# A change to a kernel

A Trainium2 kernel in raw Bass. Each change is traced through the code before it is run; then its result is given, and at the end why.

## The inputs

From the reference program:

~~~python
kernel_name = 'mk_gnn_preln_d4_gnn_r8_d6eeb2'
~~~

The reference program's inputs, by name, type and shape:

~~~text
x: float32 [1250, 512]
src: int32 [21250]
dst: int32 [21250]
edge_attr_128: float32 [21250, 128]
edge_weight: float32 [21250]
edge_weight1: float32 [21250, 1]
L0_gnn_W_self: float32 [512, 512]
L0_gnn_W_neigh: float32 [512, 512]
L0_gnn_bias: float32 [512]
L0_gnn_gamma: float32 [512]
L0_gnn_beta: float32 [512]
L1_gnn_W1: float32 [512, 256]
L1_gnn_b1: float32 [256]
L1_gnn_W2: float32 [256, 512]
L1_gnn_b2: float32 [512]
L2_gnn_W1: float32 [512, 640]
L2_gnn_b1: float32 [512]
L2_gnn_W2: float32 [512, 512]
L2_gnn_b2: float32 [512]
L2_gnn_W_ih: float32 [1536, 512]
L2_gnn_W_hh: float32 [1536, 512]
L2_gnn_b_ih: float32 [1536]
L2_gnn_b_hh: float32 [1536]
L2_gnn_gamma: float32 [512]
L2_gnn_beta: float32 [512]
L2_gnn_run_mean: float32 [512]
L2_gnn_run_var: float32 [512]
L3_gnn_W: float32 [512, 512]
L3_gnn_b: float32 [512]
~~~

## The kernel

This version passes the check below. Parts that the changes do not touch are left out, as marked.

~~~python
from contextlib import ExitStack
import concourse.bass as bass
from concourse import mybir
ACT = mybir.ActivationFunctionType
ALU = mybir.AluOpType
AX = mybir.AxisListType
F32 = mybir.dt.float32
F32R = mybir.dt.float32r
BF16 = mybir.dt.bfloat16
I32 = mybir.dt.int32
N = 1250
E = 21250
D = 512
HID = 256
NB = 10
# ... lines 16 to 21 left out
LB = 125
LT = 18
# ... lines 24 to 27 left out
class Engine:
    def __init__(self, sem):
        self.sem, self.n, self.ops, self.seen = sem, 0, [], {}
    def wait(self, *after):
        for t in after:
            if t is None:
                continue
            if isinstance(t, list):
                self.wait(*t)
                continue
            sem, value = t
            if self.seen.get(sem.name, 0) < value:
                self.seen[sem.name] = value
                self.ops.append(lambda e, sem=sem, value=value: e.wait_ge(sem, value))
    def do(self, fn, *after):
        self.wait(*after)
        self.n += 1
        self.ops.append(lambda e: fn(e).then_inc(self.sem, 1))
        return (self.sem, self.n)
    def quiet(self, fn, *after):
        self.wait(*after)
        self.ops.append(fn)
    def last(self):
        return (self.sem, self.n)
    def flag(self, cell, *after):
        self.wait(*after)
        def fn(e):
            self.reg = e.alloc_register("flag_" + self.sem.name)
            e.reg_load(self.reg, cell)
        self.ops.append(fn)
    def note(self):
        self.n += 1
        self.ops.append(lambda e: e.sem_inc(self.sem, 1))
        return (self.sem, self.n)
# ... lines 62 to 69 left out
class Slot:
    def __init__(self, sem):
        self.sem, self.n = sem, 0
    def load(self, eng, out, in_, *after):
        eng.wait(*after)
        self.n += 16
        eng.ops.append(lambda e: e.dma_start(out, in_).then_inc(self.sem, 16))
        return (self.sem, self.n)
def rows(b):
    return 128 if b < NB - 1 else N - 128 * (NB - 1)
def got(e, sem, n):
    e.wait_ge(sem, n)
    e.sem_inc(sem, -n)
def chain_ops(e, sem, *fns):
    for fn in fns:
        fn(e).then_inc(sem, 1)
        got(e, sem, 1)
def weave(*gens):
    gens = list(gens)
    while gens:
        for g in list(gens):
            if next(g, gens) is gens:
                gens.remove(g)
def gnn(nc, io, out):
    ctx = ExitStack()
    sem = lambda name: ctx.enter_context(nc.semaphore(name))
    BASE = 16512
    def sb(name, shape, dt, off):
        return nc.alloc_sbuf_tensor_at(name, shape, dt, offset=BASE + off)
    slots = {}
    def slot(name):
        if name not in slots:
            slots[name] = Slot(sem("d_" + name))
        return slots[name]
    pe, act, dve, pool, sp = (Engine(sem(n)) for n in ("s_pe", "s_act", "s_dve", "s_pool", "s_sp"))
    off = 0
    def const(name, shape, dt):
        nonlocal off
# ... lines 108 to 126 left out
    P_WP = off
    WP = const("wp", [128, 6, 320], BF16)
    SIDX = const("sidx", [128, 180], I32)
    SDL = const("sdl", [128, 180], BF16)
# ... lines 131 to 154 left out
    P_X = 19552
    assert off <= P_X, off
    P_LO = P_X + 20480
    P_HI = P_LO + 51200
    P_Y = P_HI + 51200
    P_W = P_Y + 20480
    P_H = P_W + 23296
# ... lines 162 to 165 left out
    WSN = [[sb(f"wsn{m}{p}", [128, 4, D], F32R, P_LO + 8192 * (2 * m + p)) for p in range(2)] for m in range(2)]
    WRAW = [sb(f"wraw{m}", [128, 4, D], F32, P_LO + 32768 + 8192 * m) for m in range(2)]
    BROW = sb("brow", [128, D], F32, P_LO + 49152)
    AW = sb("AW", [128, NB, NB, 128], F32, P_LO)
# ... lines 170 to 177 left out
    LR = sb("LR", [128, NB, 2 * ROW], I32, P_W)
    LASTF = sb("lastf", [128, NB], F32, P_W + 1376)
    TH = sb("th", [128, NW + 10], F32, P_W + 1440)
    CMP = sb("cmp", [128, NB, NW + 10], BF16, P_W + 2752)
# ... lines 182 to 186 left out
    W1S = [sb(f"w1s{p}", [128, NB, 128], F32, P_W + 5120 * p) for p in range(2)]
    OH = [sb(f"oh{p}", [128, 128, 4], BF16, P_W + 10240 + 3264 * p) for p in range(4)]
    RR = [sb(f"rr{p}", [128, 40, 7, 4], BF16, P_W + 10240 + 3264 * p + 1024) for p in range(4)]
    H = [sb(f"h{p}", [128, D], F32, P_H + 2048 * p) for p in range(2)]
    HT = [[sb(f"ht{s}{p}", [128, 4, 128], F32R, P_H + 4096 + 4096 * s + 2048 * p) for p in range(2)] for s in range(2)]
    XR = [sb(f"xr{i}", [128, D], F32, P_T + 2048 * i) for i in range(3)]
    W1RAW = sb("w1raw", [128, 4, HID], F32, P_Y + 16384)
    W1P = [sb(f"w1p{p}", [128, 4, HID], F32R, P_W1 + 4096 * p) for p in range(2)]
    Y = [sb(f"y{p}", [128, NB, HID], F32R, P_Y + 10240 * p) for p in range(2)]
    AHI = sb("AHI", [128, NB, NB, 128], F32R, P_HI)
    ALO = sb("ALO", [128, NB, NB, 128], F32R, P_LO)
    X1S = [sb(f"x1s{p}", [128, NB, HID], F32R, P_W + 10240 * p) for p in range(2)]
    JUNK = sb("junk", [128, D], F32, P_W + 20480)
    T1 = [sb(f"t1{i}", [128, HID], F32, P_T + 1024 * i) for i in range(2)]
    XF = [sb(f"xf{i}", [128, HID], F32, P_T + 2048 + 1024 * i) for i in range(2)]
    B2R = sb("b2r", [128, D], F32, P_T + 4096)
    W2RAW = sb("w2raw", [128, 2, D], F32, P_H)
    W2P = [sb(f"w2p{p}", [128, 2, D], F32R, P_H + 4096 + 4096 * p) for p in range(2)]
    AG = [[sb(f"ag{s}{p}", [128, 2, D], F32R, P_Y + 8192 * s + 4096 * p) for p in range(2)] for s in range(2)]
    T2 = [GAM, BET]
    HTF = [sb("htf0", [128, NB, 4, 128], F32R, P_LO), sb("htf1", [128, NB, 4, 128], F32R, P_HI)]
    VARAW = sb("varaw", [128, 4, D], F32, P_W1)
    VBRAW = sb("vbraw", [128, D], F32, P_T + 2048)
    V1R = sb("v1r", [128, D], F32, P_T)
    VA = [sb(f"va{p}", [128, 4, D], F32R, P_LO + 20480 + 8192 * p) for p in range(2)]
    VB = [sb(f"vb{p}", [128, D], F32R, P_LO + 36864 + 2048 * p) for p in range(2)]
    PB = [sb(f"pb{i}", [128, D], F32, P_W + 2048 * i) for i in range(2)]
# ... lines 214 to 221 stand in the diff
    V2 = [sb(f"v2{p}", [128, 4, D], F32R, P_HI + 20480 + 8192 * p) for p in range(2)]
    TS = [sb(f"ts{i}", [128, D], F32, P_HI + 36864 + 2048 * i) for i in range(2)]
    TT = [sb(f"tt{p}", [128, 4, 256], F32R, P_HI + 40960 + 4096 * p) for p in range(2)]
    DKS = sb("dks", [65, 1280], F32, P_HI + 40960)
    B2S = sb("b2s", [65, D], F32, P_HI + 46080)
    AGT = [sb("agt0", [128, 4, 1280], F32R, P_Y), sb("agt1", [128, 4, 1280], F32R, P_X)]
    DK = sb("dk", [65, 1280], F32R, P_GAM)
    B2K = sb("b2k", [65, D], F32R, P_WP + 1536)
    IO_S = sb("io_s", [128, LB + 1, 6], BF16, P_WP)
    PVR = sb("pvr", [40, 128], F32, P_OC)
    PV = sb("pv", [128, 40], F32, P_OC + 640)
    PK = sb("pk", [128, 20], F32, P_OC + 800)
    GW_ = [[sb("gw00", [128, 2, 4, 384], F32R, P_LO + 32768), sb("gw01", [128, 2, 4, 384], F32R, P_W)],
           [sb("gw10", [128, 2, 4, 384], F32R, P_HI + 20480), sb("gw11", [128, 2, 4, 384], F32R, P_HI + 32768)]]
    X3 = sb("x3", [128, NB, D], F32, P_W + 12288)
    gb = [P_W1 + 2048 * i for i in range(4)] + [P_T + 2048 * i for i in range(3)] + [P_LO + 45056 + 2048 * i for i in range(3)]
    GB = [[sb(f"gb{i}{n}", [128, D], F32, gb[5 * i + n]) for n in range(5)] for i in range(2)]
    W3RAW = sb("w3raw", [128, 4, D], F32, P_LO + 20480)
    W3 = [sb("w30", [128, 4, D], F32R, P_LO + 32768), sb("w31", [128, 4, D], F32R, P_W)]
    G3 = [sb("g30", [128, NB, D], F32R, P_X), sb("g31", [128, NB, D], F32R, P_Y)]
    A1R = [sb(f"a1r{i}", [128, NB, 128], F32, P_LO + 5120 * i) for i in range(2)]
    A1 = [[sb(f"a1{i}0", [128, NB, 128], F32R, P_LO + 10240 + 5120 * i), sb(f"a1{i}1", [128, NB, 128], F32R, P_HI + 5120 * i)] for i in range(2)]
# ... lines 244 to 247 left out
    def bank(b, n=1):
        return PS[:, 512 * b:512 * (b + n)]
    imprecise = dict(allow_small_or_imprecise_dtypes=True)
    pool.do(lambda e: e.iota(TH[:, 0:NW], [[4, NW]], base=0, channel_multiplier=0, **imprecise))
    c_th = pool.do(lambda e: e.iota(TH[:, NW:], [[LB, 10]], base=0, channel_multiplier=0, **imprecise))
    for t in MV:
        pool.do(lambda e, t=t: e.memset(t[:, :, :], 1.0))
    for t in VC + VD:
        pool.do(lambda e, t=t: e.memset(t[:, :], 1.0))
    for t in (ONE_B, ONE_F, DR):
        pool.do(lambda e, t=t: e.memset(t[:, :], 1.0))
# ... lines 259 to 262 left out
    c_id = pool.do(lambda e: e.tensor_scalar(IDENT[:, :], IDI[:, :], 0.0, None, op0=ALU.is_equal), c_idi)
# ... lines 264 to 266 left out
    c_io = pool.do(lambda e: e.iota(TBASE[:, :], [[LB, 10], [0, LT]], base=62, channel_multiplier=0, **imprecise))
# ... lines 268 to 271 left out
    def load_x(eng, b):
        l_x[b] = slot(f"x{b}").load(eng, X[:rows(b), b, :], io["x"][128 * b:128 * b + rows(b), :])
    def load_w(eng, m, k):
        src = io["L0_wsT" if m == 0 else "L0_wnT"]
        l_w[m][k] = slot(f"w{m}{k}").load(eng, WRAW[m][:, k, :], src[128 * k:128 * (k + 1), :])
    load_x(sp, 0)
    l_lr = slot("lr").load(act, LR[:125, :, :], ei17.rearrange("(p i) c -> p i c", i=NB))
# ... lines 279 to 282 left out
    for b in range(2, NB):
        load_x(sp, b)
        if b == 2:
            l_br = slot("brow").load(sp, BROW[:, :], io["L0_bias"].partition_broadcast(128))
# ... lines 287 to 331 left out
    weave(ln0_stats((0,)), row_starts())
    t_cmp = t_cmp[0]
    t_h, t_tr, t_hth, t_htl, t_sg, t_s, t_gh, t_gl = ({} for _ in range(8))
    t_wh = [[None] * 4, [None] * 4]
    t_wl = [[None] * 4, [None] * 4]
    def wsplit(m, k):
        t_wh[m][k] = act.do(lambda e: e.activation(WSN[m][0][:, k, :], WRAW[m][:, k, :], ACT.Copy), l_w[m][k])
        t_wl[m][k] = dve.do(lambda e: e.tensor_tensor(WSN[m][1][:, k, :], WRAW[m][:, k, :], WSN[m][0][:, k, :].bitcast(F32), ALU.subtract), t_wh[m][k])
    def norm_relu(l, b, src, scale, *after):
        n = rows(b)
        h = (H3 if l == 4 else H)[b % 2]
        t_h[l, b] = act.do(lambda e: e.activation(h[:n, :], src, ACT.Relu, bias=NMR[l][:n, b:b + 1], scale=scale[:n, :]), *after)
    def trans(l, b, ps, *after):
        n = rows(b)
        h = (H3 if l == 4 else H)[b % 2]
        for k in range(4):
# ... lines 348 to 350 left out
            else:
                t_tr[l, b] = pe.do(fn)
    def ht_hi(l, b, ps, hi, *after):
        n = rows(b)
        src = ps.rearrange("p (k n) -> p k n", k=4)[:, :, :n]
        t_hth[l, b] = act.do(lambda e: e.activation(hi[:, :, :n], src, ACT.Copy), t_tr[l, b], *after)
    def ht_lo(l, b, ps, hi, lo, *after):
        n = rows(b)
        src = ps.rearrange("p (k n) -> p k n", k=4)[:, :, :n]
        t_htl[l, b] = dve.do(lambda e: e.tensor_tensor(lo[:, :, :n], src, hi[:, :, :n].bitcast(F32), ALU.subtract), t_hth[l, b], *after)
    def sg(b):
        n = rows(b)
        hi, lo = HT[b % 2]
        banks = (bank(2 + b % 2), bank(4 + b % 2))
        mm = [(m, w, k, p) for k in range(4) for p, w in ((0, 0), (0, 1), (1, 0)) for m in range(2)]
        for j, (m, w, k, p) in enumerate(mm):
            f = lambda e, m=m, w=w, k=k, p=p: e.matmul(banks[m][:n, :], HT[b % 2][p][:, k, :n], WSN[m][w][:, k, :],
                                                       start=(k == 0 and p == w == 0), stop=(k == 3 and p == 1))
            pe.wait((t_htl if p else t_hth)[0, b], (t_wl if w else t_wh)[m][k])
            if j == 0:
                pe.wait(t_s.get(b - 2), t_gh.get(b - 2), t_gl.get(b - 2))
# ... lines 372 to 375 left out
    def sg_evac(b):
        n = rows(b)
        s, g = bank(2 + b % 2), bank(4 + b % 2)
        t_gh[b] = act.do(lambda e: e.activation(G[0][:n, b, :], g[:n, :], ACT.Copy), t_sg[b])
        t_s[b] = dve.do(lambda e: e.tensor_tensor(X[:n, b, :], s[:n, :], BROW[:n, :], ALU.add), t_sg[b], l_br, t_h[0, b])
        t_gl[b] = dve.do(lambda e: e.tensor_tensor(G[1][:n, b, :], g[:n, :], G[0][:n, b, :].bitcast(F32), ALU.subtract), t_gh[b])
# ... lines 382 to 387 left out
        fn = lambda e, i=i: e.matmul(bank(6)[:1, 8:18], ONE_B[:125, :], CMP[:125, i, NW:], start=(i == 0), stop=(i == NB - 1))
# ... lines 389 to 394 left out
        dve.do(lambda e, j=j: e.tensor_scalar(IDX[:125, j, 0:2], bank(6)[:125, 0:2], float(N - TR), float(j), ALU.min, ALU.add), t_cnt)
# ... lines 396 to 400 left out
    for g in range(3):
        for t, src, lst, name in ((GI, ei17, l_gi, "gi"), (GF, ef17, l_gf, "gf")):
            s = slot(f"{name}{g}")
            pool.wait(t_idx)
            for j in range(TR):
                s.n += 16
                pool.ops.append(lambda e, g=g, j=j, t=t, src=src, s=s: e.indirect_dma_start(
                    t[:GN[g], g, j, :], None, src, bass.IndirectOffsetOnAxis(ap=IDX[:GN[g], j, g:g + 1], axis=0)).then_inc(s.sem, 16))
            lst[g] = (s.sem, s.n)
    sp.wait(t_offs)
    s_mi = slot("mi")
    for b in range(NB):
        h, r = divmod(b, 5)
        s_mi.n += 32
        def fn(e, b=b, h=h, r=r):
            v = e.value_load(OFFS[0:1, b:b + 1], min_val=0, max_val=E - LCAP)
            for a in range(2):
                e.dma_start(MI[LT * r:LT * (r + 1), h, a, :], io["sd"][a:a + 1, bass.ds(v, LCAP)].rearrange("a (j p) -> (a j) p", p=128)).then_inc(s_mi.sem, 16)
        sp.ops.append(fn)
    l_mi = (s_mi.sem, s_mi.n)
# ... lines 421 to 459 left out
        ps = bank(6 + g % 2)
# ... lines 461 to 470 left out
        ps = bank(6 + g % 2)
# ... lines 472 to 486 left out
    t_c2 = {}
# ... lines 488 to 498 left out
        ps = bank(7)
# ... lines 500 to 569 left out
    q_ld, q_oh, q_mm, q_ev, q_cs, q_sum, q_st, q_nx, q_v, q_dr, q_dt, q_ns, q_w, q_fx, q_gi, q_z, q_ts = (
        sem("q_" + n) for n in ("ld", "oh", "mm", "ev", "cs", "sum", "st", "nx", "v", "dr", "dt", "ns", "w", "fx", "gi", "z", "ts"))
# ... lines 572 to 579 left out
    SB = sb("sb", [128, 1], F32, P_LO + 11392)
# ... lines 581 to 591 left out
    def general1_sp(e):
        for m in range(3):
            with e.Fori(0, NB) as i:
                with e.Fori(0, SN) as t:
                    got(e, q_mm, 1)
                    for a in range(2):
                        e.dma_start(SDI[:, a, 0:1], io["sd"][a:a + 1, bass.ds(t * SE, SE)].rearrange("a (e o) -> (a e) o", o=1)).then_inc(q_ld, 16)
                    if m:
                        e.dma_start(SWT[:, 0:1], io["wf"][m - 1:m, bass.ds(t * SE, SE)].rearrange("a (e o) -> (a e) o", o=1)).then_inc(q_ld, 16)
# ... lines 601 to 605 left out
                if m == 0:
                    e.dma_start(nsd[bass.ds(i * 128, 128), :], SX[:, :]).then_inc(q_dr, 16)
                else:
                    e.dma_start(amat[m - 1, bass.ds(i * 128, 128), :], SA[:, :, :].rearrange("p q d -> p (q d)")).then_inc(q_dr, 16)
                if m < 2:
                    e.dma_start(degd[m:m + 1, bass.ds(i * 128, 128)], SROW[:, :]).then_inc(q_dr, 16)
# ... lines 612 to 624 left out
    def general1_dve(e):
# ... lines 626 to 628 left out
        for m in range(3):
            chain_ops(e, q_v, lambda e: e.memset(SB[:, :], 0.0))
            with e.Fori(0, NB):
                e.memset(SQ[:, :, :], 0.0).then_inc(q_oh, 1)
                with e.Fori(0, SN):
# ... lines 634 to 644 left out
                    e.tensor_tensor(SQ[:, :, :], SM[:, :].unsqueeze(2).to_broadcast([SE, NB, 128]),
                                    SR[:, :].unsqueeze(1).to_broadcast([SE, NB, 128]), ALU.mult).then_inc(q_oh, 1)
# ... lines 647 to 709 left out
    for b in range(NB):
# ... lines 711 to 713 left out
        if b + 1 < NB:
            hi, lo = HT[(b + 1) % 2]
# ... lines 716 to 759 left out
    def build(i, k):
        x, w0, nw = batch(i, k)
        o, r = OH[x % 4], RR[x % 4]
        ps = pair(x)[:, 512 * (x % 2):512 * (x % 2 + 1)]
        pe.wait(t_oh[x], t_ev.get(x - 4 + (x + 1) % 2))
        if x == 0:
            pe.wait(t_gh[9], t_gl[9], t_gh[8], t_gl[8])
        if x == 2:
            pe.wait(t_c2["flag"], t_codes[2], t_deg["l"])
# ... lines 769 to 783 left out
        for m, (dst, after) in enumerate(((C[i % 2][:, :, :], [t_prw.get(i - 2)]),
                                          (AW[:, i, :, :], [t_sg[NB - 1], t_s[NB - 1], t_ms9]),
                                          (W1S[i % 2][:, :, :], [l_st.get(i - 2), t_cmp, t_cnt]))):
# ... lines 787 to 796 left out
    def selfloop(i):
        n = rows(i)
        pool.wait(t_all[i])
# ... lines 800 to 806 left out
    def product(i, part):
        n = rows(i)
        ps = bank(2 + i % 2)
        mm = [(q, p) for q in range(NB) for p in range(2)]
        for j in range((0, 7, 14)[part], (7, 14, 20)[part]):
# ... lines 812 to 814 left out
            if j == 0:
                pe.wait(t_all[i], t_s[8], t_s[9], t_gh[9], t_gl[9], t_pr.get(i - 2))
# ... lines 817 to 849 left out
    def y_prod(j):
        n = rows(j)
        ps = bank(1)[:n, 0:HID]
        hi, lo = HT[j % 2]
        mm = [(k, a, w) for k in range(4) for a, w in ((0, 0), (0, 1), (1, 0))]
        for x, (k, a, w) in enumerate(mm):
            fn = lambda e, k=k, a=a, w=w, x=x: e.matmul(ps, HT[j % 2][a][:, k, :n], W1P[w][:, k, :], start=(x == 0), stop=(x == 11))
            pe.wait((t_htl if a else t_hth)[2, j], t_w1)
            if x == 0:
                pe.wait(t_yh.get(j - 1), t_yl.get(j - 1))
# ... lines 860 to 939 left out
    t_p1, t_xf, t_xh, t_xl, t_p2, t_agh, t_agl, t_w2, t_t2, t_ss, t_x2, t_hadd, t_p, t_pb = ({} for _ in range(14))
# ... lines 941 to 945 left out
    def prod1(d):
        n = rows(d)
        ps = bank(2 + d % 2)[:n, 0:HID]
        mm = [(q, a, w) for q in range(NB) for a, w in ((0, 0), (0, 1), (1, 0))]
        for x, (q, a, w) in enumerate(mm):
            kk = rows(q)
            fn = lambda e, q=q, a=a, w=w, kk=kk, x=x: e.matmul(ps, (AHI, ALO)[a][:kk, d, q, :n], Y[w][:kk, q, :], start=(x == 0), stop=(x == len(mm) - 1))
            if x == 0:
                pe.wait(t_ah[d], t_al[d], t_yh[9], t_yl[9], t_yh[8], t_yl[8], t_pr[8], t_pr[9], t_xf.get(d - 2))
# ... lines 955 to 969 left out
    for d in range(NB):
# ... lines 971 to 975 left out
        weave(*work)
        work = []
    weave(conv1(NB - 1))
    l_v1 = slot("v1r").load(sp, V1R[:, :], io["L2_b1"].partition_broadcast(128), t_xl[9], t_xl[8])
    l_vb = slot("vbraw").load(sp, VBRAW[:, :], io["L2_W1T"][D:D + 128, :], t_xl[9], t_xl[8])
    CH = [(0, 4), (4, 4), (8, 2)]
    def prod2(c):
        b0, nb = CH[c]
        for f in range(2):
            ps = bank(4 + 2 * (c % 2) + f)[:, 0:128 * nb]
            mm = [(q, a, w) for q in range(NB) for a, w in ((0, 0), (1, 0), (0, 1))]
            for x, (q, a, w) in enumerate(mm):
# ... lines 988 to 990 left out
                if x == 0:
                    pe.wait(t_xl[9], t_agl.get((c - 2, f)), t_ev[max(t_ev)])
                if x < len(mm) - 1:
                    pe.quiet(fn)
                else:
                    t_p2[c, f] = pe.do(fn)
    def prod2_evac(c):
        b0, nb = CH[c]
        for f in range(2):
            ps = bank(4 + 2 * (c % 2) + f)[:, 0:128 * nb]
            hi, lo = AG[c % 2]
            t_agh[c, f] = act.do(lambda e, f=f, ps=ps: e.activation(hi[:, f, 0:128 * nb], ps, ACT.Copy), t_p2[c, f], t_p1[9], t_w2.get(3) if c == 2 else None)
            t_agl[c, f] = dve.do(lambda e, f=f, ps=ps: e.tensor_tensor(lo[:, f, 0:128 * nb], ps, hi[:, f, 0:128 * nb].bitcast(F32), ALU.subtract), t_agh[c, f])
            yield
    def w2prod(b):
        n = rows(b)
        c = b // 4
        ps = bank(2 + b % 2)[:n, :]
        j = 128 * (b % 4)
        mm = [(f, a, w) for f in range(2) for a, w in ((0, 0), (0, 1), (1, 0))]
        for x, (f, a, w) in enumerate(mm):
            fn = lambda e, f=f, a=a, w=w, x=x: e.matmul(ps, AG[c % 2][a][:, f, j:j + n], W2P[w][:, f, :], start=(x == 0), stop=(x == 5))
            pe.wait(t_agh[c, f], t_agl[c, f], t_w2p)
            if x == 0:
                pe.wait(t_t2.get(b - 2), t_xf[9], t_xf[8])
            if x < 5:
                pe.quiet(fn)
            else:
                t_w2[b] = pe.do(fn)
    def conv2(b):
        n = rows(b)
        t_t2[b] = dve.do(lambda e: e.scalar_tensor_tensor(T2[b % 2][:n, :], bank(2 + b % 2)[:n, :], DINV[:n, b:b + 1], B2R[:n, :], ALU.mult, ALU.add),
                         t_w2[b], l_b2, t_x2.get(b - 2), t_ss.get(b - 2), t_x1[9], t_xb[9])
# ... lines 1024 to 1045 left out
    pd = nc.dram_tensor("p_scratch", [N, D], F32).ap()
    xhd = nc.dram_tensor("xh_scratch", [N, D], F32).ap()
    l_pd, l_xh = {}, {}
    def add_h(b):
        n = rows(b)
        t_hadd[b] = pool.do(lambda e: e.tensor_tensor(X[:n, b, :], X[:n, b, :], H[b % 2][:n, :], ALU.add), t_h[3, b], t_x2[b])
        l_xh[b] = slot("xh").load(sp, xhd[128 * b:128 * b + n, :], X[:n, b, :], t_hadd[b])
    def p_prod(b):
        n = rows(b)
        ps = bank(6 + b % 2)[:n, :]
        mm = [(k, a, w) for k in range(4) for a, w in ((0, 0), (0, 1), (1, 0))]
        for x, (k, a, w) in enumerate(mm):
            fn = lambda e, k=k, a=a, w=w, x=x: e.matmul(ps, HTF[a][:, b, k, :n], VA[w][:, k, :], start=(x == 0), stop=(x == 11))
            pe.wait((t_htl if a else t_hth)[3, b], t_va[w][k])
            if x == 0:
                pe.wait(t_pb.get(b - 2), t_agl[1, 0], t_agl[1, 1])
            if x < 11:
                pe.quiet(fn)
            else:
                t_p[b] = pe.do(fn)
    def p_evac(b):
        n = rows(b)
        t_pb[b] = dve.do(lambda e: e.tensor_tensor(PB[b % 2][:n, :], bank(6 + b % 2)[:n, :], V1R[:n, :], ALU.add), t_p[b], l_v1, l_pd.get(b - 2), t_p2[2, 0], t_p2[2, 1])
        yield
        l_pd[b] = slot(f"pd{b % 2}").load(sp, pd[128 * b:128 * b + n, :], PB[b % 2][:n, :], t_pb[b])
    prod2(0)
    weave(prod2_evac(0))
# ... lines 1073 to 1075 left out
    for k in range(4):
        t_va[0].append(act.do(lambda e, k=k: e.activation(VA[0][:, k, :], VARAW[:, k, :], ACT.Copy), l_va, t_p2[1, 0], t_p2[1, 1]))
        t_va[1].append(pool.do(lambda e, k=k: e.tensor_tensor(VA[1][:, k, :], VARAW[:, k, :], VA[0][:, k, :].bitcast(F32), ALU.subtract), t_va[0][k]))
    t_vb.append(act.do(lambda e: e.activation(VB[0][:, :], VBRAW[:, :], ACT.Copy), l_vb, t_p2[1, 0], t_p2[1, 1]))
    t_vb.append(pool.do(lambda e: e.tensor_tensor(VB[1][:, :], VBRAW[:, :], VB[0][:, :].bitcast(F32), ALU.subtract), t_vb[0]))
    for p in range(2):
        t_pad = pool.do(lambda e, p=p: e.memset(HTF[p][:, NB - 1, :, N - 1152:].bitcast(F32), 0.0), t_p2[0, 0], t_p2[0, 1])
    weave(prod2_evac(1))
    for st in range(NB + 5):
        if st < NB:
            w2prod(st)
            weave(conv2(st))
        if st == 3:
            prod2(2)
            weave(prod2_evac(2))
        b = st - 3
        if 0 <= b < NB:
            norm_relu(3, b, X[:rows(b), b, :], YD[b + 1][:, 1:2], t_ln[3][b], t_x2[b], t_tr.get((3, b - 2)), t_hadd.get(b - 2), t_w2p)
            add_h(b)
            trans(3, b, bank(b % 2), t_hth.get((3, b - 2)), t_htl.get((3, b - 2)))
            ht_hi(3, b, bank(b % 2), HTF[0][:, b], t_p2[0, 0], t_p2[0, 1], t_p2[1, 1] if b > 3 else None, t_p2.get((2, 1)) if b > 7 else None)
# ... lines 1097 to 1102 left out
        if 0 <= st - 1 < NB:
            work = [chain2(st - 1, st - 2), seq(*other)]
            weave(*work)
            weave(l1_add(st - 1))
        elif 0 <= st - 2 < NB:
            weave(chain2(st - 1, st - 2), seq(*other))
        else:
            weave(seq(*other))
    t_io = pool.do(lambda e: e.iota(IO_S[:, :, :], [[1, LB + 1], [0, 6]], base=-62, channel_multiplier=0, **imprecise), t_build[max(t_build)], t_oh[max(t_oh)])
    for p, t in ((0, t_p2[2, 1]), (1, t_hadd[9])):
        t_apad = pool.do(lambda e, p=p: e.memset(AGT[p][:, :, N:].bitcast(F32), 0.0), t, t_w2[9], (slot("xh").sem, slot("xh").n))
    l_v2 = slot("v2raw").load(sp, V2RAW[:, :, :], io["L2_W2T"].rearrange("(k p) o -> p k o", p=128), t_va)
    t_v2 = [[], []]
    for k in range(4):
        t_v2[0].append(act.do(lambda e, k=k: e.activation(V2[0][:, k, :], V2RAW[:, k, :], ACT.Copy), l_v2, t_p2[2, 1]))
        t_v2[1].append(pool.do(lambda e, k=k: e.tensor_tensor(V2[1][:, k, :], V2RAW[:, k, :], V2[0][:, k, :].bitcast(F32), ALU.subtract), t_v2[0][k]))
    t_k = [pool.do(lambda e: e.memset(DKS[:, :], 0.0), t_p2[2, 1]), pool.do(lambda e: e.memset(B2S[:, :], 0.0))]
    t_k = [pool.do(lambda e: e.memset(DK[:, :].bitcast(F32), 0.0), t_x2[9], t_xf[9]),
           pool.do(lambda e: e.memset(B2K[:, :].bitcast(F32), 0.0), t_oh[max(t_oh)])]
    for r in (0, 32, 64):
        l_k = [slot("dks").load(sp, DKS[r:r + 1, :N], degd[0:1, 0:N], t_k),
               slot("b2s").load(sp, B2S[r:r + 1, :], io["L2_b2"].rearrange("(a n) -> a n", a=1), t_k)]
    for r in (0, 32, 64):
        t_k = [act.do(lambda e, r=r: e.activation(DK[r:r + 1, :], DKS[r:r + 1, :], ACT.Copy), l_k),
               act.do(lambda e, r=r: e.activation(B2K[r:r + 1, :], B2S[r:r + 1, :], ACT.Copy), l_k)]
    t_k = t_k + [dve.do(lambda e: e.tensor_tensor(DK[64:65, :], DKS[64:65, :], DK[64:65, :].bitcast(F32), ALU.subtract), t_k),
                 dve.do(lambda e: e.tensor_tensor(B2K[32:33, :], B2S[32:33, :], B2K[32:33, :].bitcast(F32), ALU.subtract), t_k)]
    for p in range(2):
        t_tpad = pool.do(lambda e, p=p: e.memset(TT[p][:, :, 2 * LB:].bitcast(F32), 0.0), t_k)
    r0 = 0
    for name, n in (("L2_b_ih", 12), ("L2_b_hh", 12), ("L2_gamma", 4), ("L2_beta", 4), ("L2_run_mean", 4), ("L2_run_var", 4)):
        l_pv = slot("pvr").load(sp, PVR[r0:r0 + n, :], io[name].rearrange("(m p) -> m p", p=128), t_build[max(t_build)])
        r0 += n
    NU = NB * LT // 2
    UB = LT // 2
    t_ea, t_eal, t_z, t_zp, t_zh, t_zl, t_sc, t_s2, t_ts, t_tt, t_tth, t_ttl, t_ag, t_agth, t_agtl = ({} for _ in range(15))
    l_ea, l_zp = {}, {}
# ... lines 1140 to 1146 stand in the diff
            if i:
                v = v + 128 * i
            e.dma_start(EAR[c % 3][:, :, :].rearrange("p t n -> p (t n)"), io["eaT"][:, bass.ds(v, 768)]).then_inc(s.sem, 16)
        sp.ops.append(fn)
        l_ea[c] = (s.sem, s.n)
    def ea_split(u):
# ... lines 1153 to 1170 stand in the diff
    def z_prod(u):
        for h in range(2):
            ps = bank(2 * (u % 2) + h)
            for x, (a, w) in enumerate(((0, 0), (0, 1), (1, 0))):
                fn = lambda e, a=a, w=w, x=x, h=h, ps=ps: e.matmul(ps, EA[u % 4][a][:, h, :], VB[w][:, :], start=(x == 0), stop=(x == 2))
                pe.wait((t_eal if a else t_ea)[u], t_vb, t_zp.get(u - 2), t_hth[3, 8], t_htl[3, 8], t_hth[3, 9], t_htl[3, 9], t_t2[8], t_t2[9])
                if (h, x) == (1, 2):
                    t_z[u] = pe.do(fn)
# ... lines 1179 to 1210 stand in the diff
        ps = bank(4 + b % 2)
        for k in range(4):
            fn = lambda e, k=k: e.transpose(ps[:, 128 * k:128 * k + LB], TS[b % 2][:LB, 128 * k:128 * (k + 1)], IDENT[:LB, :LB])
            if k < 3:
                pe.quiet(fn, t_ts[b], l_tf[b])
            else:
                t_tt[b] = pe.do(fn)
    def tt_hi(b):
        hi = TT[0][:, :, LB * (b % 2):LB * (b % 2 + 1)]
        t_tth[b] = act.do(lambda e: e.activation(hi, tview(b), ACT.Copy), t_tt[b], t_ag.get(b // 2 - 1), t_tpad)
    def tt_lo(b):
        hi, lo = (TT[p][:, :, LB * (b % 2):LB * (b % 2 + 1)] for p in range(2))
        t_ttl[b] = dve.do(lambda e: e.tensor_tensor(lo, tview(b), hi.bitcast(F32), ALU.subtract), t_tth[b], t_ag.get(b // 2 - 1))
        yield
    def agg(j, m):
        ps = bank(6 + m // 2)[:, 256 * (m % 2):256 * (m % 2 + 1)]
        pe.quiet(lambda e: e.matmul(ps, B2K[:, 128 * m:128 * (m + 1)], DK[:, 2 * LB * j:2 * LB * j + 256], start=True, stop=False),
                 t_k, t_agth.get(j - 1), t_agtl.get(j - 1), t_pb[8], t_pb[9])
        mm = [(k, a, w) for k in range(4) for a, w in ((0, 0), (1, 0), (0, 1))]
        for x, (k, a, w) in enumerate(mm):
            fn = lambda e, k=k, a=a, w=w, x=x: e.matmul(ps, V2[w][:, k, 128 * m:128 * (m + 1)], TT[a][:, k, :], start=False, stop=(x == 11))
            pe.wait(*((t_ttl if a else t_tth)[2 * j + i] for i in range(2)), t_v2)
            if (m, x) == (3, 11):
                t_ag[j] = pe.do(fn)
            else:
                pe.quiet(fn)
    def agg_hi(j):
        src = bank(6, 2).rearrange("p (m n) -> p m n", m=4)[:, :, :2 * LB]
        dst = AGT[0][:, :, 2 * LB * j:2 * LB * (j + 1)]
        t_agth[j] = act.do(lambda e: e.activation(dst, src, ACT.Copy), t_ag[j], t_w2[9], t_apad)
    def agg_lo(j):
        src = bank(6, 2).rearrange("p (m n) -> p m n", m=4)[:, :, :2 * LB]
        dst, hi = (AGT[p][:, :, 2 * LB * j:2 * LB * (j + 1)] for p in (1, 0))
        t_agtl[j] = dve.do(lambda e: e.tensor_tensor(dst, src, hi.bitcast(F32), ALU.subtract), t_agth[j], t_apad)
        yield
    t_gate, t_gwh, t_gwl = {}, {}, {}
    l_gw = {}
    def load_gw(m):
        out, src = GRAW[:, :, :, :].rearrange("p a k n -> p (a k) n"), io["L2_Wg"][m].rearrange("p a k n -> p (a k) n")
        for a, b, after in ((0, 8, t_z.get(NU - 1)),) if m == 0 else ((0, 8, t_gwl[m - 1]),):
            l_gw[m] = slot(f"graw{a}").load(sp, out[:, a:b, :], src[:, a:b, :], after)
# ... lines 1252 to 1255 left out
    UO = sb("uo", [SE, 5, LB], F32, P_H + 3072)
    UT = sb("ut", [LB, D], F32, P_H + 6144)
    def general2_sp(e):
        for g in range(2):
            with e.Fori(0, SN) as t:
                got(e, q_mm, 1)
                for a in range(2):
                    e.dma_start(UI[:, a:a + 1], io["sd"][a:a + 1, bass.ds(t * SE, SE)].rearrange("a (e o) -> (a e) o", o=1)).then_inc(q_ld, 16)
                e.dma_start(UE[:, :], io["eaT"][:, bass.ds(t * SE, SE)]).then_inc(q_ld, 16)
# ... lines 1265 to 1274 left out
    def general2_pool(e):
        for g in range(2):
            with e.Fori(0, SN):
                got(e, q_ld, 48)
                e.indirect_dma_start(UP[:, :], None, pd, bass.IndirectOffsetOnAxis(ap=UI[:, 0:1], axis=0)).then_inc(q_gi, 16)
        got(e, q_w, 1)
    def general2_pe(e):
        def spread(start, stop):
            got(e, q_oh, 1)
            for j in range(5):
                t = e.matmul(bank(j)[:LB, :], UO[:, j, :], UP[:, :], start=start, stop=stop)
# ... lines 1286 to 1296 left out
    def general2_dve(e):
        for ticket in [t_hth[3, 9], t_htl[3, 9], t_pb[9], t_pb[8], t_t2[8], t_t2[9], l_pd[8], l_pd[9], t_io, t_h[3, 9], t_tr[3, 9], t_hadd[8], t_hadd[9], *t_vb]:
            e.wait_ge(*ticket)
        chain_ops(e, q_v, lambda e: e.memset(SDL[:, :], 2000.0), lambda e: e.memset(UP[:, :], 0.0))
        for g in range(2):
            e.memset(UO[:, :, :], 0.0).then_inc(q_oh, 1)
            with e.Fori(0, SN):
                got(e, q_z, 1)
                chain_ops(
                    e, q_v,
                    lambda e: e.tensor_tensor(UP[:, :], bank(5)[:SE, :], UP[:, :], ALU.add),
                    lambda e: e.tensor_scalar(UP[:, :], UP[:, :], 0.0, None, ALU.max),
                    lambda e: e.tensor_scalar(UF[:, 0:1], UI[:, 1:2], float(62 + 5 * LB * g), None, ALU.subtract),
                    *(lambda e, j=j: e.tensor_scalar(UO[:, j, :], IO_S[:SE, :LB, 0], float(LB * j), UF[:, 0:1], ALU.add, ALU.is_equal) for j in range(4)))
                e.tensor_scalar(UO[:, 4, :], IO_S[:SE, :LB, 0], float(4 * LB), UF[:, 0:1], ALU.add, ALU.is_equal).then_inc(q_oh, 1)
            got(e, q_ev, 1)
            e.memset(UO[:, :, :], 0.0).then_inc(q_oh, 1)
            for j in range(5):
                got(e, q_ev, 1)
                chain_ops(e, q_v, lambda e: e.tensor_copy(UT[:, :], bank(j)[:LB, :]))
                e.sem_inc(q_st, 1)
            got(e, q_nx, 1)
        e.sem_inc(q_w, 3)
    for eng, part in ((sp, general2_sp), (pool, general2_pool), (pe, general2_pe), (dve, general2_dve)):
        eng.branch(part)
    l_tf = {}
    def fix_t(b):
        sp.wait(t_ts[b])
        def fix(e):
            e.dma_start(TS[b % 2][:LB, :], tsd[b]).then_inc(q_ts, 16)
# ... lines 1327 to 1381 stand in the diff
    t = dve.do(lambda e: e.tensor_scalar(PK[:, 16:20], PV[:, 36:40], 1e-5, None, ALU.add), t_pv)
    res = []
    weave(rsqrt(PK[:, 16:20], PK[:, 8:12], 4, [t], res))
    t = dve.do(lambda e: e.tensor_tensor(PK[:, 8:12], PK[:, 8:12], PV[:, 24:28], ALU.mult), res[0])
    t = dve.do(lambda e: e.tensor_tensor(PK[:, 12:16], PK[:, 8:12], PV[:, 32:36], ALU.mult), t)
    t_pk = dve.do(lambda e: e.tensor_tensor(PK[:, 12:16], PV[:, 28:32], PK[:, 12:16], ALU.subtract), t)
    t_gr, t_gz, t_tn, t_gn, t_hh, t_gd, t_gt, t_x3 = ({} for _ in range(8))
    l_x3 = {}
    for b in range(NB):
        l_x3[b] = slot("x3").load(sp, X3[:rows(b), b, :], xhd[128 * b:128 * b + rows(b), :], t_z[NU - 1], t_zl[NU - 1], t_sc[NU - 1], (slot("xh").sem, slot("xh").n))
    l_x3 = l_x3[NB - 1]
    def gw_split(m):
        hi, lo = GW_[m % 2]
        t_gwh[m] = []
        for a in range(2):
            t_gwh[m].append(act.do(lambda e, a=a: e.activation(hi[:, a, :, :], GRAW[:, a, :, :], ACT.Copy), l_gw[m], t_gate.get((m - 2, 2, 3)), t_z[NU - 1], t_sc[NU - 1], t_ag[NB // 2 - 1] if m else None))
        ts = []
        for a in range(2):
            ts.append(pool.do(lambda e, a=a: e.tensor_tensor(lo[:, a, :, :], GRAW[:, a, :, :], hi[:, a, :, :].bitcast(F32), ALU.subtract), t_gwh[m][a]))
        t_gwl[m] = ts
    def gates(m, c):
# ... lines 1403 to 1405 left out
        hi, lo = GW_[m % 2]
        w2 = (hi, lo)
        for x, (g, mats) in enumerate(((0, (1, 0)), (2, (1,)), (2, (0,)), (1, (1, 0)))):
            ps = bank(4 * i + x)[:, :n]
            mm = [(mat, k, a, w) for mat in mats for k in range(4) for a, w in ((0, 0), (1, 0), (0, 1))]
            for y, (mat, k, a, w) in enumerate(mm):
# ... lines 1412 to 1414 left out
                if y == 0:
                    pe.wait(t_gwh[m], t_gwl[m], t_agth[NB // 2 - 1], t_agtl[NB // 2 - 1], t_pad, t_apad, free_gate(m, c, x))
# ... lines 1417 to 1420 left out
    def prev(m, c, d):
        x = 3 * m + c - d
        return divmod(x, 3) if x >= 0 else None
    def free_gate(m, c, x):
        q = prev(m, c, 2)
        if q is None:
            return [t_zp[NU - 1], t_zp[NU - 2], t_tth[NB - 1], t_ttl[NB - 1], t_tth[NB - 2], t_ttl[NB - 2], t_pv, t_agth[NB // 2 - 1], t_agtl[NB // 2 - 1]]
        return [t_x3[q]] if x == 0 else [t_tn[q]] if x in (1, 2) else [t_gz[q]]
    def gru(m, c):
# ... lines 1430 to 1434 left out
        after = [t_gd[q], t_gt[q]] if q else [t_sc[NU - 1], t_z[NU - 1], t_v2]
# ... lines 1436 to 1443 left out
        t = dve.do(lambda e: e.tensor_tensor(DD, HH, T, ALU.subtract), t_gn[m, c], t_hh[m, c], after)
# ... lines 1445 to 1455 left out
        ps = bank(4 * i)
# ... lines 1457 to 1471 left out
    for s3 in range(13):
        m, c = divmod(s3, 3)
        if s3 < 12:
# ... lines 1475 to 1479 left out
            weave(gru(m, c))
        if s3 >= 1:
            weave(gru_out(*divmod(s3 - 1, 3)))
    l_w3 = slot("w3raw").load(sp, W3RAW[:, :, :], io["L3_WT"].rearrange("(k p) o -> p k o", p=128), t_gwh[3], t_gwl[3])
    l_b3 = slot("b3r").load(sp, B3R[:, :], io["L3_b"].partition_broadcast(128), t_gt[3, 2], t_gt[3, 1], t_gd[3, 2])
    t_w3 = [[], []]
    for k in range(4):
        t_w3[0].append(act.do(lambda e, k=k: e.activation(W3[0][:, k, :], W3RAW[:, k, :], ACT.Copy), l_w3, t_gate[2, 2, 3]))
        t_w3[1].append(pool.do(lambda e, k=k: e.tensor_tensor(W3[1][:, k, :], W3RAW[:, k, :], W3[0][:, k, :].bitcast(F32), ALU.subtract), t_w3[0][k]))
    t_g3, t_g3h, t_g3l, t_a1h, t_a1l, t_o, t_xo = ({} for _ in range(7))
    l_a1, l_out = {}, {}
    def load_a1(b):
        l_a1[b] = slot(f"a1r{b % 2}").load(sp, A1R[b % 2][:, :, :rows(b)], aw1d[b].rearrange("p (q d) -> p q d", q=NB)[:, :, :rows(b)],
                                           t_a1h.get(b - 2), t_a1l.get(b - 2), l_st[8], l_st[9], t_gate[3, 2, 3])
    def a1_split(b):
        n = rows(b)
        t_a1h[b] = act.do(lambda e: e.activation(A1[b % 2][0][:, :, :n], A1R[b % 2][:, :, :n], ACT.Copy), l_a1[b], t_o.get(b - 2), t_gate[3, 2, 3])
        t_a1l[b] = pool.do(lambda e: e.tensor_tensor(A1[b % 2][1][:, :, :n], A1R[b % 2][:, :, :n], A1[b % 2][0][:, :, :n].bitcast(F32), ALU.subtract), t_a1h[b], t_o.get(b - 2), t_hh[3, 2])
# ... lines 1498 to 1507 left out
    def g3_prod(b):
        n = rows(b)
        ps = bank(2 + b % 2)[:n, :]
        mm = [(k, a, w) for k in range(4) for a, w in ((0, 0), (0, 1), (1, 0))]
        for x, (k, a, w) in enumerate(mm):
            fn = lambda e, k=k, a=a, w=w, x=x: e.matmul(ps, HT3[b % 2][a][:, k, :n], W3[w][:, k, :], start=(x == 0), stop=(x == 11))
            pe.wait((t_htl if a else t_hth)[4, b], t_w3[w][k])
            if x == 0:
                pe.wait(t_g3h.get(b - 2), t_g3l.get(b - 2))
# ... lines 1517 to 1520 left out
    def g3_hi(b):
        n = rows(b)
        t_g3h[b] = act.do(lambda e: e.activation(G3[0][:n, b, :], bank(2 + b % 2)[:n, :], ACT.Copy), t_g3[b], t_gate[3, 2, 3])
    def g3_lo(b):
        n = rows(b)
        t_g3l[b] = dve.do(lambda e: e.tensor_tensor(G3[1][:n, b, :], bank(2 + b % 2)[:n, :], G3[0][:n, b, :].bitcast(F32), ALU.subtract), t_g3h[b])
        yield
    def o_prod(b):
        n = rows(b)
        ps = bank(4 + b % 2)[:n, :]
        mm = [(q, a, w) for q in range(NB) for a, w in ((0, 0), (0, 1), (1, 0))]
        for x, (q, a, w) in enumerate(mm):
            kk = rows(q)
            fn = lambda e, q=q, a=a, w=w, kk=kk, x=x: e.matmul(ps, A1[b % 2][a][:kk, q, :n], G3[w][:kk, q, :], start=(x == 0), stop=(x == len(mm) - 1))
            if x == 0:
                pe.wait(t_a1h[b], t_a1l[b], t_g3h[9], t_g3l[9], t_xo.get(b - 2))
# ... lines 1537 to 1540 left out
    def out_add(b):
# ... lines 1542 to 1544 left out
        l_out[b] = slot(f"out{b % 2}").load(sp, out[128 * b:128 * b + n, :], X3[:n, b, :], t_xo[b])
    t_xb3 = {}
    for c, (b0, nb) in enumerate(CH):
        for b in range(b0, b0 + nb):
            weave(lnstat(4, b, X3[:rows(b), b, :], t_x3[3, c]))
# ... lines 1550 to 1553 left out
    for b in range(NB + 1):
        if b < NB:
# ... lines 1556 to 1559 left out
            hi, lo = HT3[b % 2]
# ... lines 1561 to 1572 left out
    sp.wait(*l_out.values())
# ... lines 1574 to 1615 left out
~~~

## The check

Each version is built for the chip and then run in the instruction-level simulator with its race detector on. The run must end, and the outputs must be finite and agree with the reference within bounds. A version can fail by a data race, a semaphore race, a deadlock, NaN or inf, wrong values, a read of memory that it has not written, or a refusal by the build. The simulator fills memory that was never written with NaN and refuses most reads of bytes that still belong to an earlier tile.

## Change 1, to the kernel above

~~~diff
--- before.py
+++ after.py
@@ -214,8 +214,8 @@
     GRAW = sb("graw", [128, 2, 4, 384], F32, P_LO + 20480)
     EAR = [sb(f"ear{i}", [128, 6, 128], F32, P_LO + 40960 + 3072 * i) for i in range(3)]
     EA = [[sb(f"ea{i}{p}", [128, 2, 128], F32R, P_LO + 20480 + 1024 * (2 * i + p)) for p in range(2)] for i in range(4)]
-    SH = [sb(f"sh{i}", [128, LB + 1, 6], F32R, P_W + 3072 * i) for i in range(2)]
-    ZP = [sb(f"zp{i}", [128, 2, D], F32, P_W + 6144 + 4096 * i) for i in range(5)]
+    SH = [sb(f"sh{i}", [128, LB + 1, 6], F32R, (P_W, P_W + 3072, P_LO + 28672)[i]) for i in range(3)]
+    ZP = [sb(f"zp{i}", [128, 2, D], F32, P_W + (6144 + 4096 * i if i < 5 else 43008)) for i in range(6)]
     ZSH = [sb(f"zsh{i}", [128, 2, D], F32R, P_W + 26624 + 4096 * i) for i in range(3)]
     ZSL = [sb("zsl0", [128, 2, D], F32R, P_W + 38912), sb("zsl1", [128, 2, D], F32R, P_LO + 32768)]
     V2RAW = sb("v2raw", [128, 4, D], F32, P_W1)
@@ -1140,7 +1140,7 @@
     def load_ea(c):
         b, i = divmod(6 * c, LT)
         s = slot(f"ear{c % 3}")
-        sp.wait(t_ea.get(3 * (c - 3) + 2), t_eal.get(3 * (c - 3) + 2), t_p2[2, 1], t_p2[2, 0])
+        sp.wait([t_eal.get(3 * (c - 3) + i) for i in range(3)], t_p2[2, 1], t_p2[2, 0])
         s.n += 16
         def fn(e):
             v = e.value_load(OFFS[0:1, b:b + 1], min_val=0, max_val=E - LCAP)
@@ -1153,18 +1153,31 @@
         raw = EAR[u // 3 % 3][:, 2 * (u % 3):2 * (u % 3) + 2, :]
         hi, lo = EA[u % 4]
         t_ea[u] = act.do(lambda e: e.activation(hi[:, :, :], raw, ACT.Copy), l_ea[u // 3], t_z.get(u - 4), t_p[9], l_pd[8], l_pd[9])
-        t_eal[u] = pool.do(lambda e: e.tensor_tensor(lo[:, :, :], raw, hi[:, :, :].bitcast(F32), ALU.subtract), t_ea[u])
+        t_eal[u] = (dve if added(u) else pool).do(lambda e: e.tensor_tensor(lo[:, :, :], raw, hi[:, :, :].bitcast(F32), ALU.subtract), t_ea[u])
+    def added(u):
+        return u % 2 == 1 and u < NU - 8
+    slot_of, last_in = {}, {}
+    def zslot(u):
+        if u not in slot_of:
+            i = 3 * added(u) + sum(added(x) == added(u) for x in range(u)) % 3
+            slot_of[u] = (i, last_in.get(i))
+            last_in[i] = u
+        return slot_of[u]
     def gather(u):
-        s = slot(f"zp{u % 5}")
-        pool.wait(t_zl.get(u - 5), l_pd[8], l_pd[9], t_c2["c"], t_tr[3, 8], t_tr[3, 9], t_w2[9], t_hadd[9])
+        i, before = zslot(u)
+        s = slot(f"zp{i}")
+        pool.wait(t_zl.get(before), l_pd[8], l_pd[9], t_c2["c"], t_tr[3, 8], t_tr[3, 9], t_w2[9], t_hadd[9])
+        op = dict(compute_op=ALU.add) if added(u) else {}
+        if added(u):
+            pool.wait(t_zp[u])
         for h in range(2):
             s.n += 16
             pool.ops.append(lambda e, h=h: e.indirect_dma_start(
-                ZP[u % 5][:, h, :], None, pd, bass.IndirectOffsetOnAxis(ap=SIDX[:, 2 * u + h:2 * u + h + 1], axis=0)).then_inc(s.sem, 16))
+                ZP[i][:, h, :], None, pd, bass.IndirectOffsetOnAxis(ap=SIDX[:, 2 * u + h:2 * u + h + 1], axis=0), **op).then_inc(s.sem, 16))
         l_zp[u] = (s.sem, s.n)
     def scatter_rows(g):
-        t_s2[g] = dve.do(lambda e: e.tensor_tensor(SH[g % 2][:, :, :], IO_S[:, :, :], SDL[:, 6 * g:6 * g + 6].unsqueeze(1).to_broadcast([128, LB + 1, 6]), ALU.is_equal),
-                         t_io, t_c2["c"], t_sc.get(3 * (g - 2) + 2), t_p[9], t_pb[9], l_pd[8], l_pd[9])
+        t_s2[g] = dve.do(lambda e: e.tensor_tensor(SH[g % 3][:, :, :], IO_S[:, :, :], SDL[:, 6 * g:6 * g + 6].unsqueeze(1).to_broadcast([128, LB + 1, 6]), ALU.is_equal),
+                         t_io, t_c2["c"], [t_sc.get(3 * (g - 3) + i) for i in range(3)], t_p[9], t_pb[9], l_pd[8], l_pd[9])
         yield
     def zbank(u):
         return bank(2 * (u % 2), 2)
@@ -1179,32 +1192,41 @@
                 else:
                     pe.quiet(fn)
     def z_add(u):
-        z = ZP[u % 5][:, :, :].rearrange("p h n -> p (h n)")
-        t_zp[u] = dve.do(lambda e: e.tensor_tensor(z, zbank(u), z, ALU.add), t_z[u], l_zp[u])
-        yield
-    def z_hi(u):
-        t_zh[u] = act.do(lambda e: e.activation(ZSH[u % 3][:, :, :], ZP[u % 5][:, :, :], ACT.Relu), t_zp[u], t_sc.get(u - 3), t_v2)
-    def z_lo(u):
-        t_zl[u] = dve.do(lambda e: e.scalar_tensor_tensor(ZSL[u % 2][:, :, :], ZP[u % 5][:, :, :], 0.0, ZSH[u % 3][:, :, :].bitcast(F32), ALU.max, ALU.subtract),
-                         t_zh[u], t_sc.get(u - 2), t_pb[9], t_pb[8], t_p[9])
-        yield
-    def scatter(u):
-        b, j = divmod(u, UB)
+        z = ZP[zslot(u)[0]][:, :, :].rearrange("p h n -> p (h n)")
+        if added(u):
+            t_zp[u] = act.do(lambda e: e.activation(z, zbank(u), ACT.Copy), t_z[u], t_zl.get(zslot(u)[1]), t_pb[9], t_w2[9], t_tr[3, 9], t_tr[3, 8], t_hadd[9], t_hadd[8], l_pd[8], l_pd[9])
+        else:
+            t_zp[u] = dve.do(lambda e: e.tensor_tensor(z, zbank(u), z, ALU.add), t_z[u], l_zp[u])
+    def z_hi(k):
+        u = order[k]
+        t_zh[u] = act.do(lambda e: e.activation(ZSH[k % 3][:, :, :], ZP[zslot(u)[0]][:, :, :], ACT.Relu), t_zp[u], l_zp[u], t_sc.get(before(k, 3)), t_v2)
+    def z_lo(k):
+        u = order[k]
+        t_zl[u] = dve.do(lambda e: e.scalar_tensor_tensor(ZSL[k % 2][:, :, :], ZP[zslot(u)[0]][:, :, :], 0.0, ZSH[k % 3][:, :, :].bitcast(F32), ALU.max, ALU.subtract),
+                         t_zh[u], t_sc.get(before(k, 2)), t_pb[9], t_pb[8], t_p[9])
+    def scatter(k):
+        u = order[k]
+        b = u // UB
+        mates = [x for x in order if x // UB == b]
         ps = bank(4 + b % 2)[:LB, :]
         for h in range(2):
             t = 2 * u + h
             for p in range(2):
-                z = (ZSH[u % 3], ZSL[u % 2])[p]
-                fn = lambda e, p=p, h=h, t=t, z=z: e.matmul(ps, SH[t // 6 % 2][:, :LB, t % 6], z[:, h, :], start=(j == h == p == 0), stop=(j == UB - 1 and h == p == 1))
+                z = (ZSH[k % 3], ZSL[k % 2])[p]
+                first, end = u == mates[0] and h == p == 0, u == mates[-1] and h == p == 1
+                fn = lambda e, h=h, t=t, z=z, first=first, end=end: e.matmul(ps, SH[t // 6 % 3][:, :LB, t % 6], z[:, h, :], start=first, stop=end)
                 pe.wait(t_s2[t // 6], t_zh[u], t_zl[u] if p else None)
-                if j == h == p == 0:
+                if first:
                     pe.wait(t_tth.get(b - 2), t_ttl.get(b - 2), t_agl[1, 0], t_agl[1, 1], t_agl[0, 0], t_agl[0, 1])
                 if h == p == 1:
                     t_sc[u] = pe.do(fn)
                 else:
                     pe.quiet(fn)
+        if u == mates[-1]:
+            t_scb[b] = t_sc[u]
+        return u == mates[-1]
     def t_out(b):
-        t_ts[b] = act.do(lambda e: e.activation(TS[b % 2][:LB, :], bank(4 + b % 2)[:LB, :], ACT.Copy), t_sc[UB * b + UB - 1], t_tt.get(b - 2), t_p2[2, 1])
+        t_ts[b] = act.do(lambda e: e.activation(TS[b % 2][:LB, :], bank(4 + b % 2)[:LB, :], ACT.Copy), t_scb[b], t_tt.get(b - 2), t_p2[2, 1])
     def tview(b):
         return bank(4 + b % 2).rearrange("p (k n) -> p k n", k=4)[:, :, :LB]
     def t_trans(b):
@@ -1327,55 +1349,64 @@
             e.wait_ge(q_ts, 16 * (b + 1))
         sp.branch(fix)
         l_tf[b] = sp.note()
+    AHEAD, LAG = 4, 3
+    turn = {u: u + AHEAD * added(u) for u in range(NU)}
+    order = sorted(range(NU), key=lambda u: (turn[u], u))
+    t_scb = {}
+    def before(k, n):
+        return order[k - n] if k >= n else None
     for c in range(3):
         load_ea(c)
-    for u in range(4):
-        gather(u)
-        if u < 3:
-            ea_split(u)
+    for u in range(3):
+        ea_split(u)
+    ahead = [u for u in range(NU) if not added(u)]
+    for u in range(3):
+        gather(ahead.pop(0))
     load_ea(3)
     weave(scatter_rows(0))
-    LAG = 3
-    for u in range(NU + LAG + 10):
-        v = u - LAG
-        b, j = divmod(v, UB)
-        old = b - 1 if 1 <= b <= NB else None
-        if u < NU:
-            z_prod(u)
-        if 0 <= v < NU:
-            scatter(v)
-        if old is not None:
-            if j == 1:
-                t_trans(old)
-            if old % 2 and 3 <= j <= 6:
-                agg(old // 2, j - 3)
-        if u < NU:
-            weave(z_add(u))
-        if old is not None and j == 2:
-            tt_hi(old)
-        if old is not None and old % 2 and j == 7:
-            agg_hi(old // 2)
-        if u < NU:
-            z_hi(u)
-        if 0 <= u - 1 < NU:
-            weave(z_lo(u - 1))
+    weave(scatter_rows(1))
+    k, rows_made, later = 0, 2, {}
+    def consume(k):
+        nonlocal rows_made
+        at = lambda x, *fns: later.setdefault(k + x, []).extend(fns)
+        for fn in later.pop(k, []):
+            fn()
+        v = k - LAG
+        if 0 <= v < NU and scatter(v):
+            b = order[v] // UB
+            at(1, lambda: t_out(b), lambda: fix_t(b))
+            at(3, lambda: t_trans(b))
+            at(4, lambda: tt_hi(b))
+            at(5, lambda: weave(tt_lo(b)))
+            if b % 2:
+                for m in range(4):
+                    at(6 + m, lambda m=m: agg(b // 2, m))
+                at(10, lambda: agg_hi(b // 2))
+                at(11, lambda: weave(agg_lo(b // 2)))
+        if k < NU:
+            z_hi(k)
+        if 0 <= k - 1 < NU:
+            z_lo(k - 1)
+        if rows_made < NU // 3 and v >= 0 and (v >= NU or order[v] >= 3 * (rows_made - 2)):
+            weave(scatter_rows(rows_made))
+            rows_made += 1
+    for u in range(NU):
+        z_prod(u)
+        z_add(u)
         if u + 3 < NU:
             ea_split(u + 3)
             if (u + 3) % 3 == 2 and (u + 3) // 3 + 3 < NU // 3:
                 load_ea((u + 3) // 3 + 3)
-        if u + 4 < NU:
-            gather(u + 4)
-        if 0 <= v < NU:
-            if v % 3 == 0 and v // 3 + 1 < NU // 3:
-                weave(scatter_rows(v // 3 + 1))
-            if j == UB - 1:
-                t_out(b)
-                fix_t(b)
-        if old is not None:
-            if j == 2:
-                weave(tt_lo(old))
-            if old % 2 and j == 7:
-                weave(agg_lo(old // 2))
+        if added(u):
+            gather(u)
+        while k < NU and turn[order[k]] <= u:
+            consume(k)
+            k += 1
+        while ahead and ahead[0] <= u + 4 and zslot(ahead[0])[1] in t_zl:
+            gather(ahead.pop(0))
+    while k < NU + LAG or later:
+        consume(k)
+        k += 1
     t_pv = pe.do(lambda e: e.transpose(bank(7)[:, 0:40], PVR[:, :], IDENT[:40, :40]), l_pv, t_agth[NB // 2 - 1], t_agtl[NB // 2 - 1])
     t_pv = dve.do(lambda e: e.tensor_copy(PV[:, :], bank(7)[:, 0:40]), t_pv)
     t_pk = dve.do(lambda e: e.tensor_tensor(PK[:, 0:8], PV[:, 0:8], PV[:, 12:20], ALU.add), t_pv)
~~~

### Trace

1. The diff, hunk by hunk.
- Buffers: `SH` goes from 2 to 3 slots, with SH[2] at P_LO+28672. `ZP` goes from 5 to 6, with ZP[5] at P_W+43008.
- `load_ea`: the wait becomes the three `t_eal` of chunk c-3.
- `ea_split`: the low part of an added unit moves to DVE.
- `added`, `zslot`, `gather`: odd units below NU-8=82 use ZP[3..5] and gather with `compute_op=ALU.add`. The others use ZP[0..2].
- `scatter_rows`: modulo 3, and it waits on the `t_sc` of group g-3 by `.get`.
- `z_add`, `z_hi`, `z_lo`, `scatter`, `t_out`: indexed by position k in `order`. Banks 0-3 hold z and banks 4-5 hold the scatter sums.
- Main loop: replaced by `order`, `consume`, `later` and `rows_made`.

2. Space. SH is 126*6*4 = 3024 bytes, so SH[2] is P_LO+28672..31696. EA ends at P_LO+28672 and ZSL[1] starts at P_LO+32768, so neither touches it. VA[1] (P_LO+28672..36864) does, and `scatter_rows` waits `t_p[9]`, its last reader. GRAW (P_LO+20480..32768) also covers SH[2], and `load_gw(0)` names only `t_z`. Its call is not printed. The printed SP stream before the gates has `fix_t(9)` with `sp.wait(t_ts[b])`, and `t_ts[9]` follows `t_scb[9]`. A call placed after that is ordered.

3. ZP[5] is P_H+19712..23808. The definitions of P_T and P_W1 are left out. Could it cover V2RAW? If so, the first writer is ACT in `z_add(5)`. ACT already passed `z_hi(0)`, which waits `t_v2`, both the ACT and Pool halves, at u=0. V1R and VBRAW readers are covered by `t_pb[9]`, and by `t_vb` through `t_z[5]`. Those readers have ended.

4. EA. `ea_split(u)` on DVE waits `t_ea[u]`, which waits `t_z.get(u - 4)`. `load_ea(3)` comes after `ea_split(0..2)`, so all three `t_eal` exist. In the loop chunk c is loaded after unit 3(c-3)+2 is split. EAR reuse is ordered on both engines.

5. Order by hand. turn[u] is u for even units and u+4 for added ones: (0,0), (2,2), (4,4), (5,1), (6,6), (7,3), (8,8), (9,5), (10,10), (11,7). So order = 0, 2, 4, 1, 6, 3, 8, 5, 10, 7, and so on. The tail is 82, 79, 83, 84, 81, 85..89, so unit 89 is last.

6. Is every gather emitted before its `z_add` reads `l_zp[u]`? Units 0, 2, 4 are gathered first. Unit 6 needs t_zl[0], emitted in consume(1) at u=2, so gather(6) is at u=2. At the tail, gather(84) is at u=81, 85 at u=83, 86 at u=84 and 89 at u=87. All precede their use.

7. Added slots: unit 1 is in ZP[3] and so is 7. `z_add(7)` waits t_zl[1], emitted in consume(4) at u=6. The gather waits `t_zp[u]`, and `z_hi` waits `l_zp[u]`. The Trainium skill's DMA page allows an accumulate from the GpSimd queue and asks that nothing else touch the bytes in between. These two waits give that order. The keyword `compute_op` cannot be checked on printed lines.

8. ZSH and ZSL: `z_hi(k)` waits the scatter of order[k-3], emitted at the start of the same consume. `z_lo(k-1)` waits that of order[k-3] too. Both are in time.

9. Scatter banks. Unit 10 (batch 1, bank 5) scatters before unit 7 (batch 0, bank 4), in separate banks. Batch 0 ends with order[9]=7, scattered in consume(12), with `tt_lo(0)` in consume(17). The first unit of batch 2 is 18=order[16], scattered in consume(19). Its wait on `t_ttl.get(0)` finds a ticket. Batch 1 ends in consume(22), `tt_lo(1)` is in 27, and batch 3 starts in 29. At the end, batch 9 finishes in 92 and `agg_lo(4)` runs in 103, reached through `or later`. The banks hold up.

10. SH reuse. The writer of group g overwrites group g-3 and waits `[t_sc.get(3 * (g - 3) + i) for i in range(3)]`. Do those tickets all exist when it is emitted? The gate is `order[v] >= 3 * (rows_made - 2)`.
- consume(3): v=0, order[0]=0 >= 0, so group 2 is made and rows_made=3.
- consume(4): v=1, order[1]=2 >= 3 is false.
- consume(5): v=2, `scatter(2)` is unit 4, and 4 >= 3 is true. `scatter_rows(3)` is emitted and writes SH[0].
- Its wait looks up t_sc[0], t_sc[1], t_sc[2]. Units 0 and 2 are scattered. Unit 1 is order[3], scattered only in consume(6). `t_sc.get(1)` is None, and `Engine.wait` skips None.

11. Does anything else order it? Unit 1 reads t=2 and 3, so SH[0] columns 2 and 3, with `pe.wait(t_s2[0], t_zh[1], t_zl[1])`. t_zl[1] is DVE work from consume(4), ahead of t_s2[3] in DVE's queue, so it gives no order against the overwrite. Between them PE has z_prod(8) at u=8, which waits t_zp[6] (DVE, u=6), t_ea[8] and t_eal[8] (both emitted at u=5), all before `scatter_rows(3)` at u=7. In the other direction DVE waits only up to t_sc[2] and t_sc[0]. `z_add(8)` comes after the DVE write. The DVE write of SH[0] and the PE read for unit 1 are therefore unordered both ways.

12. The values are at risk as well. If DVE goes first, unit 1 is scattered with group 3's one-hot rows. The same gap recurs: an even unit w passes the gate while odd units down to about w-3 are still pending. A middle case is g=9: w=22 >= 21 opens it, while unit 19 (turn 23) of group 6 is still unscattered.

13. Weighing. The accumulating gather, the slots, the banks and the tail close. The SH[0] overwrite has no ordering from its first reuse, whatever the timing. The detector should report the DVE write against the PE read before any output is compared; wrong values are the second symptom. The forecast is a data race on SH[0].

Verdict before the run: it fails with a data race (chance of passing: 4 in 100).

### Result

The version failed with a data race.

~~~text
RaceCondition: Single-core race (core 0)
WRITE(sh0_254) without proper synchronization with prior op READ(sh0_254) which is PE instruction #2404, but this WRITE is only synchronized with PE instructions through #2397.
Prior Instruction I-3312 :  PE Matmult wait:S[s_act]>=283 out=[dt.float32@PS_set+2048:[[4096, 125], [1, 512]]] in=[dt.float32r@zsh0_263_set:[[1024, 128], [1, 512]], dt.float32r@sh0_254_set+2:[[756, 128], [6, 125]]] start_tensor_calc=False stop_tensor_calc=False tile_size=(128, 128) tile_position=(0, 0) 
Current Instruction I-8510 : DVE TensorTensor out=[dt.float32r@sh0_254_set:[[756, 128], [1, 756]]] in=[dt.bfloat16@io_s_281_set:[[756, 128], [1, 756]], dt.bfloat16@sdl_63_set+18:[[180, 128], [0, 126], [1, 6]]] op=AluOpType.is_equal  update:S[s_dve]++1
~~~

## Trying a fix

Steps 10 and 11 found it. The DVE write I-8510 (`sh0_254`, `sdl` offset 18, hence group 3) is synchronized with PE only through #2397, while #2404 (I-3312) reads `sh0_254_set+2` with `zsh0_263`: unit 1 at position 3. The `rows_made` gate must require all three scatter tickets of the replaced group.

~~~diff
--- before.py
+++ after.py
@@ -1388,5 +1388,5 @@
         if 0 <= k - 1 < NU:
             z_lo(k - 1)
-        if rows_made < NU // 3 and v >= 0 and (v >= NU or order[v] >= 3 * (rows_made - 2)):
+        if rows_made < NU // 3 and v >= 0 and all(x in t_sc for x in range(max(0, 3 * (rows_made - 3)), 3 * (rows_made - 2))):
             weave(scatter_rows(rows_made))
             rows_made += 1
~~~

Group g now follows all scatters of group g-3, so its wait names three real tickets. The risk is a missing `t_s2` at build. Unit 1 is scattered in consume(6), and group 3 is first used in consume(11). For even g the release turn is 3g-3 and first use 3g; for odd g they are 3g-4 and 3g+1. Group 29 opens at unit 79, before 87. Untested accumulation and left-out buffer layouts remain the larger risk. Chance of passing: 77 in 100.

The patched version passed the check.

The run bears out the repaired gate: no race or missing `t_s2` ticket remains; it was not run on a chip. This cures the fault and keeps three `SH` slots, at the price of later emission of some groups. Accumulation and layouts passed only as part of the whole. The forecast says "for odd g they are 3g-4 and 3g+1", but group 29's first use is turn 87, which is 3g, since unit 87 is not added.

## Why change 1 failed

A buffer may be overwritten only after every earlier reader of it has finished, in whatever order the units run. In the kernel before change 1, ascending scatter order with `t_sc.get(3 * (g - 2) + 2)` protected SH.

A chip would be exposed too. The rule, from the Trainium skill's architecture overview: engines run in parallel, and unsynchronised access to the same memory is a real hazard. Wrong rows on a chip: not run.

The trace in hindsight. The trace's forecast was right. Step 10 decided it. A statement in step 11 is false: "DVE waits only up to t_sc[2] and t_sc[0]". `z_lo(4)`, emitted just before the write, waits `t_sc.get(before(k, 2))`, which is t_sc[4]. The conclusion stands, because unit 1 is scattered after unit 4. Step 1 is wrong that `z_add` and `t_out` are indexed by position k: `z_add(u)` still takes the unit and `t_out(b)` the batch. Only `z_hi`, `z_lo` and `scatter` take k.

Step 2 rested on the unprinted call of `load_gw(0)`, step 3 on the left-out P_T and P_W1, and step 7 left `compute_op` open. The patched version keeps all three and passed, so the check raised no objection there. Step 12's further cases, such as g=9, are closed by the same gate.

To carry over. When a change reorders the units that release a buffer, check that every ticket that its reuse wait needs for ordering already exists when that wait is emitted. A `.get` that returns None drops the wait silently, and a threshold on the latest unit does not show that earlier-numbered units are done.
